# A change to a kernel

A Trainium2 kernel in raw Bass. Each change is traced through the code before it is run; then its result is given, and at the end why.

## The inputs

The reference program's inputs, by name, type and shape:

~~~text
x: float32 [2, 512, 1024]
ctx_4096: float32 [2, 1024, 1024]
L0_attn_Wqkv: float32 [1024, 768]
L0_attn_bqkv: float32 [768]
L0_attn_Wo: float32 [256, 1024]
L0_attn_bo: float32 [1024]
L0_xattn_x1_scale: float32 [1]
L0_xattn_x1_zp: float32 [1]
L0_xattn_x2_scale: float32 [1]
L0_xattn_x2_zp: float32 [1]
L0_ffn_c1_w: float32 [16, 1024]
L0_ffn_c2_w: float32 [3584, 16]
L0_ffn_w1: float32 [3584, 1024]
L0_ffn_w2t: float32 [3584, 1024]
~~~

## The kernel

This version passes the check below. Parts that the changes do not touch are left out, as marked.

~~~python
from contextlib import ExitStack
import concourse.bass as bass
from concourse import mybir
P = 128
F32 = mybir.dt.float32
F32R = mybir.dt.float32r
BF16 = mybir.dt.bfloat16
ALU = mybir.AluOpType
ACT = mybir.ActivationFunctionType
AX = mybir.AxisListType
KB = 1024
BANK = 512
U1_BANK = 4
# ... lines 14 to 20 stand in the diff
def job_order():
    both = lambda kind, a: [(kind, a, 0), (kind, a, 1)]
    jobs = both("T1", 0) + both("T1", 1) + both("T1", 2) + [("V", 0, 0)] + both("T1", 3)
    jobs += [("V", 0, 1), ("Q", 0, 0), ("R", 0), ("Q", 0, 1), ("R", 1), ("Q", 0, 2), ("Q", 0, 3), ("V", 1, 0)]
# ... lines 25 to 41 left out
PLAIN = 2
FIRST_ORDER = [(0, 0), (1, 0), (0, 1), (1, 1)]
PLAIN_ORDER = [(0, 1), (1, 1), (0, 0), (1, 0)]
FAST_ORDER = [(0, 0), (1, 1), (0, 1), (1, 0)]
C_BANK = {(0, 0): 4, (0, 1): 2, (1, 1): 1, (1, 0): 0}
FIRST_C_BANK = {(0, 0): 5, (1, 0): 0, (0, 1): 2, (1, 1): 1}
# ... lines 48 to 53 stand in the diff
def nth(*job):
    return JOBS.index(job)
def last_in(b):
# ... lines 57 to 59 left out
def nth_chain(rnd, t):
    return next(n for n, (r, first, count) in enumerate(CHAINS) if r == rnd and first <= t < first + count)
def decoder_layer(nc, x_in, xT_in, ctx_in, wqkv, bqk, bv, wo, bo, s1, z1, s2, z2, c1, c2, w1, w2, out):
    D = x_in.shape[2]
    NT = x_in.shape[0]
    NB = 2
    TB = NT // NB
    KD = D // P
    HD = wqkv.shape[3]
    DC = HD // P
    RANK = c1.shape[2]
    SLOTS = P // RANK
    BLK = 64
    NG = c2.shape[0]
# ... lines 74 to 79 stand in the diff
    def at(name, kb, shape, dt):
        t = nc.alloc_sbuf_tensor_at(name, shape, dt, offset=base + int(kb * KB))
        size = 2 if dt == BF16 else 4
        for d in shape[1:]:
            size *= d
        assert base + int(kb * KB) + size <= nc.sbuf_usable_end, name
        return t
    x = at("x", 0, [P, NT, D], F32)
    xT_hi = [at(f"xT_hi{b}", 32 + 32 * b, [P, KD, SB], F32R) for b in range(NB)]
    xT_lo = [at(f"xT_lo{b}", 48 + 32 * b, [P, KD, SB], F32R) for b in range(NB)]
    xT_raw = at("xT_raw", 80, [P, KD, SB], F32)
# ... lines 91 to 117 left out
    H = KD // 2
    T_hi = {n: at(f"T{n}_hi", 96 + 16 * i, [P, H, SB], F32R) for i, n in enumerate((1, 2, 4))}
    T_lo = {n: at(f"T{n}_lo", 104 + 16 * i, [P, H, SB], F32R) for i, n in enumerate((1, 2, 4))}
    h_hi = at("h_hi", 144, [P, GJ, NT * P], F32R)
    h_lo = at("h_lo", 152, [P, GJ, NT * P], F32R)
    w2_hi = at("w2_hi", 160, [P, GJ, D], F32R)
    w2_lo = at("w2_lo", 168, [P, GJ, D], F32R)
    lo_r11, lo_r12, lo_r21, lo_r22, cut_tmp, lo_A11, lo_S1, slot0, slot1, slot2 = (
        at(n, 176 + 2 * i, [P, H, P], F32R) for i, n in enumerate((
            "lo_r11", "lo_r12", "lo_r21", "lo_r22", "cut_tmp", "lo_A11", "lo_S1", "slot0", "slot1", "slot2")))
    r11, r12, r21, r22, tmp = (at(n, 176 + 2 * i, [P, H, P], F32) for i, n in enumerate((
        "r11", "r12", "r21", "r22", "tmp")))
    raws = (r11, r12, r21, r22)
    T_raw = {n: at(f"T{n}_raw", 104 + 16 * i, [P, H, SB], F32) for i, n in enumerate((1, 2, 4))}
    T_raw[3] = at("T3_raw", 80, [P, H, SB], F32)
    T3_part = at("T3_part", 64, [P, H, SB], F32)
# ... lines 134 to 139 stand in the diff
    bo_b = at("bo_b", 200, [P, D], F32)
    bv_b = at("bv_b", 204, [P, HD], F32)
    smalls = [206.0]
    def small(name, shape, dt):
        t = at(name, smalls[0], shape, dt)
        size = 2 if dt == BF16 else 4
        for d in shape[1:]:
            size *= d
        smalls[0] += (size + 31) // 32 * 32 / KB
# ... lines 149 to 155 stand in the diff
    order = small("order", [P, BLK], BF16)
    stats = small("stats", [P, NT, 12], F32)
    sdev = small("sdev", [P, NT], F32)
    mv = small("mv", [P, NT, 2], F32)
    rstd = small("rstd", [P, NT], F32)
    nmr = small("nmr", [P, NT], F32)
# ... lines 162 to 164 left out
    smax = small("smax", [P, NT], F32)
    nbias = small("nbias", [P, NT], F32)
    qmul = small("qmul", [P, NT], F32)
    qadd = small("qadd", [P, NT], F32)
    psum_row = small("psum_row", [P, NT], F32)
    q1_sum = small("q1_sum", [P, NT], F32)
# ... lines 171 to 176 left out
    with ExitStack() as ctx:
        banks = ctx.enter_context(nc.psum_tensor("bank", [P, 8 * BANK], F32))
        bank = [banks[:, i * BANK:(i + 1) * BANK] for i in range(8)]
# ... lines 180 to 184 left out
        q1T_bank = bank[7][:, :].bitcast(BF16)
        def sem(name):
            return ctx.enter_context(nc.semaphore(name))
        x_loaded = [sem(f"x_loaded{t}") for t in range(NT)]
# ... lines 189 to 196 left out
        r_loaded = [sem(f"r_loaded{i}") for i in range(4)]
        w2_loaded = [sem(f"w2_loaded{j}") for j in range(2)]
        stored = sem("stored")
# ... lines 200 to 205 stand in the diff
        hi_done = sem("hi_done")
        bank_free = sem("bank_free")
        vec = sem("vec")
# ... lines 209 to 234 left out
        q1T_done = sem("q1T_done")
# ... lines 236 to 249 left out
        comb_done = sem("comb_done")
        w2_hi_done = sem("w2_hi_done")
        w2_lo_done = sem("w2_lo_done")
# ... lines 253 to 259 stand in the diff
        pick_ready = sem("pick_ready")
        prod_done = sem("prod_done")
        p1_copied = sem("p1_copied")
        sum_done = sem("sum_done")
        hid_done = sem("hid_done")
# ... lines 265 to 268 left out
        def job_bank(*job):
            return bank[nth(*job) % RING]
# ... lines 271 to 274 left out
        def token_pair(p, h):
            return (slice(None), slice(4 * h, 4 * h + 4), slice(2 * p * P, 2 * (p + 1) * P))
        def on_act(rnd, t):
            return rnd == 2 or rnd == 1 and t < TB
        def nth_var(rnd, t):
            return t if rnd == 1 else TB + t
        def value_halves(b, i):
# ... lines 282 to 288 stand in the diff
            return (g - PLAIN) * 7 + 4 * PLAIN
        def fast(g, per, n):
            return (g - PLAIN) * per + (n + 1)
        def summed(g, name):
            return fast(g, len(SUMS), SUMS.index(name))
        def c_order(g):
            if isinstance(g, int) and g < PLAIN:
                return PLAIN_ORDER if g else FIRST_ORDER
            return FAST_ORDER
        def tile_order(g):
            first = isinstance(g, int) and g == 0
            return list(range(NT)) if first else list(range(TB, NT)) + list(range(TB))
        def c_bank(g, r, b):
            first = isinstance(g, int) and g == 0
            return (FIRST_C_BANK if first else C_BANK)[r, b]
        def pair_order(g):
            swapped = isinstance(g, int) and 0 < g < PLAIN
            return (2, 3, 0, 1) if swapped else (0, 1, 2, 3)
        def unit_banks(g):
            return FIRST_BANKS if isinstance(g, int) and g == 0 else UNIT_BANKS
        def last_unit_on(g, b):
            return max(p for p in range(NU) if unit_banks(g)[p] == b)
        def xT_block(a, b):
            return xT_hi[b][:, H * a:H * a + H, :], xT_lo[b][:, H * a:H * a + H, :]
        B11, B12, B21, B22 = xT_block(0, 0), xT_block(0, 1), xT_block(1, 0), xT_block(1, 1)
# ... lines 314 to 320 stand in the diff
            def load_x(*tiles):
                for t in tiles:
                    sp.dma_start(x[:, t, :], x_in[t]).then_inc(x_loaded[t], 16)
            def load_W(i, *halves):
                for h in halves:
                    k = slice(h * KD // 2, (h + 1) * KD // 2)
                    sp.dma_start(W_raw[:, i, k, :], wqkv[i][:, k, :]).then_inc(W_loaded[i][h], 16)
# ... lines 328 to 331 left out
            for dst, src in ((bqk_s[:, :], bqk), (bv_b[:, :], bv.partition_broadcast(P)),
                             (bo_b[:, :], bo.partition_broadcast(P))):
                sp.dma_start(dst, src).then_inc(bias_loaded, 16)
# ... lines 335 to 337 left out
            sp.dma_start(xT_raw[:, :, :], xT_in).then_inc(xT_loaded, 16)
            for i, src in enumerate((s1, z1, s2, z2)):
                sp.dma_start(qp[:, i:i + 1], src.partition_broadcast(P)).then_inc(qp_loaded, 16)
            sp.wait_ge(mm_done, nth("Q", 0, 3) + 1)
            for i in range(NB * KD):
                if i >= 4:
                    sp.wait_ge(q2_done, i - 3)
                sp.dma_start(ctx_slot[i % 4], ctx_in[i]).then_inc(ctx_loaded[i % 4], 16)
            def load_r(g, i):
                r, a = divmod(i, 2)
                sp.dma_start(raws[i][:, :, :].rearrange("p k m -> p (k m)"),
                             w1[g * GJ + r][:, a * BANK:(a + 1) * BANK]).then_inc(r_loaded[i], 16)
            def load_w2(g, j):
                sp.dma_start(w2_raw[:, j, :], w2[g * GJ + j]).then_inc(w2_loaded[j], 16)
            def load_c2(g):
                for i in range(SLOTS):
                    sp.dma_start(c2_raw[RANK * i:RANK * (i + 1), :], c2[g]).then_inc(c2_loaded, 16)
            sp.wait_ge(mm_done, nth("V", 1, 1) + 1)
            sp.dma_start(c1_raw[:, :, :], c1).then_inc(c1_loaded, 16)
            sp.wait_ge(mm_done, nth("O", 1, 1) + 1)
            for i in range(4):
                load_r(0, i)
            for j in range(GJ):
                load_w2(0, j)
            sp.wait_ge(mm_done, nth("CB", 1, 1) + 1)
# ... lines 363 to 379 stand in the diff
                t = tile_order(NG - 1)[p // 2]
                sp.wait_ge(unit_added, (NG - 1) * NU + p + 1)
                sp.dma_start(out[t], x[:, t, :]).then_inc(stored, 16)
            t = tile_order(NG - 1)[NT - 1]
            for n in range(2):
                c = slice(n * BANK, (n + 1) * BANK)
                sp.wait_ge(unit_added, (NG - 1) * NU + NU - 1 + n)
                sp.dma_start(out[t][:, c], x[:, t, c]).then_inc(stored, 16)
            sp.wait_ge(stored, 16 * (NT + 1))
        @block.gpsimd
        def _(pool):
            nc.gpsimd.memset(id_f[:, :], 0.0).then_inc(ident_zeroed, 1)
            pool.wait_ge(ident_zeroed, 1)
            nc.gpsimd.affine_select(out=id_f[:, :], in_=id_f[:, :], compare_op=ALU.not_equal, fill=1.0,
                                    base=0, pattern=[[-1, P]], channel_multiplier=1).then_inc(ident_ready, 1)
            for n, i in enumerate(W_ORDER):
                for h in range(2):
# ... lines 397 to 401 left out
                    nc.gpsimd.tensor_tensor(W_lo[:, i, k, :], W_raw[:, i, k, :], W_hi[:, i, k, :].bitcast(F32),
                                            ALU.subtract).then_inc(W_lo_done, 1)
            pool.wait_ge(bias_loaded, 48)
            def add_bo(*tiles):
                for t in tiles:
# ... lines 407 to 410 left out
                    nc.gpsimd.tensor_tensor(x[:, t, :], x[:, t, :], bo_b[:, :], ALU.add).then_inc(bo_added, 1)
            def lo_xT(p):
                for h in range(2):
                    pool.wait_ge(xT_hi_done, 2 * p + h + 1)
                    at_pair = token_pair(p, h)
                    nc.gpsimd.tensor_tensor(xT_lo[1][at_pair], xT_raw[at_pair], xT_hi[1][at_pair].bitcast(F32),
                                            ALU.subtract).then_inc(xT_lo_done, 1)
# ... lines 418 to 422 left out
            def add_q2(b, i):
                if i == 1:
                    if b == 0:
                        pool.wait_ge(bo_added, NT)
# ... lines 427 to 431 left out
                add = q2_sum[b][:, :].bitcast(F32) if i > 1 else q2[b][:, 0, :]
                nc.gpsimd.tensor_tensor(q2_sum[b][:, :], add, q2[b][:, i, :],
                                        ALU.add).then_inc(q2_summed if i == KD - 1 else summing, 1)
            def cut_Wo():
                pool.wait_ge(Wo_hi_done, 1)
                nc.gpsimd.tensor_tensor(Wo_lo[:, :, :], Wo_raw[:, :, :], Wo_hi[:, :, :].bitcast(F32),
                                        ALU.subtract).then_inc(Wo_lo_done, 1)
            def convert_ctx(*tiles):
                for i in tiles:
# ... lines 441 to 443 left out
                    nc.gpsimd.tensor_scalar(q2[i // KD][:, i % KD, :], ctx_slot[i % 4], -(ROUND + CENTRE), 1.0,
                                            ALU.add, ALU.mult).then_inc(q2_done, 1)
# ... lines 446 to 463 left out
            nc.gpsimd.tensor_tensor(odd, c1_wide.to_broadcast([P, KD, SLOTS // 2, RANK]), odd.bitcast(F32),
                                    ALU.subtract).then_inc(c1_done, 1)
            for i in range(1, KD):
                add_q2(1, i)
            def add_corr(t):
                pool.wait_ge(normed, TB + t + 1)
                pool.wait_ge(bank_free, nth("CB", t // TB, 1) + 1)
                nc.gpsimd.tensor_tensor(x[:, t, :], x[:, t, :], corr[:, t // TB, :], ALU.add).then_inc(corr_added, 1)
            def norm3(t):
# ... lines 473 to 475 left out
                nc.gpsimd.tensor_scalar(xn3[t % 4][:, :], x[:, t, :], rstd[:, t:t + 1], nmr[:, t:t + 1], ALU.mult,
                                        ALU.add).then_inc(normed3, 1)
            def lo_A(g, i, raw, hi, lo):
                pool.wait_ge(A_hi_done, cuts_before(g) + (i + 1))
                nc.gpsimd.tensor_tensor(lo[:, :, :], raw[:, :, :], hi[:, :, :].bitcast(F32), ALU.subtract).then_inc(A_lo_done, 1)
            def lo_w2(g, j):
                pool.wait_ge(w2_hi_done, g * GJ + (j + 1))
                nc.gpsimd.tensor_tensor(w2_lo[:, j, :], w2_raw[:, j, :], w2_hi[:, j, :].bitcast(F32), ALU.subtract).then_inc(w2_lo_done, 1)
# ... lines 484 to 486 left out
            def T_step(dst, a, b, op, half):
                k = slice(2 * half, 2 * half + 2)
                a, b = (v[:, k, :].bitcast(F32) for v in (a, b))
                nc.gpsimd.tensor_tensor(dst[:, k, :], a, b, op).then_inc(T_summing, 1)
# ... lines 491 to 496 left out
            def sum_T2(half):
                T_step(T_raw[2], B22[0], T_raw[1], ALU.subtract, half)
                T_step(T_raw[2], T_raw[2], B22[1], ALU.add, half)
            def sum_T4(half):
                T_step(T_raw[4], B21[0], T_raw[2], ALU.subtract, half)
                T_step(T_raw[4], T_raw[4], B21[1], ALU.add, half)
            def sum_T3(half):
                T_step(T3_part, B22[0], B12[0], ALU.subtract, half)
                T_step(T3_part, T3_part, B22[1], ALU.add, half)
                T_step(T_raw[3], T3_part, B12[1], ALU.subtract, half)
            def lo_T(n, half):
                pool.wait_ge(T_hi_done, 2 * (1, 2, 4, 3).index(n) + half + 1)
                k = slice(2 * half, 2 * half + 2)
                nc.gpsimd.tensor_tensor(T_lo[n][:, k, :], T_raw[n][:, k, :], T_hi[n][:, k, :].bitcast(F32),
                                        ALU.subtract).then_inc(T_lo_done, 1)
            plain_lo(0, 0)
# ... lines 513 to 519 stand in the diff
                plain_lo(0, i)
            for t in range(6, NT):
                norm3(t)
            lo_w2(0, 0)
            lo_w2(0, 1)
            pool.wait_ge(bank_free, NJ)
            pool.wait_ge(mm_done, nth("XA", NT - 1, 1) + 1)
# ... lines 527 to 537 left out
            lo_w2(1, 0)
            lo_w2(1, 1)
            lo_T(2, 0)
            lo_T(2, 1)
            pool.wait_ge(hid_done, 4 * (PLAIN - 1) + 2)
# ... lines 543 to 545 left out
            lo_T(4, 1)
            lo_T(3, 0)
            lo_T(3, 1)
# ... lines 549 to 554 stand in the diff
                combine(g, 0, tmp, r21, r22, ALU.add)
                lo_A(g, 0, r11, slot0, lo_A11)
                lo_A(g, 1, tmp, slot1, lo_S1)
                combine(g, 1, tmp, tmp, r11, ALU.subtract)
                combine(g, 2, r21, r11, r21, ALU.subtract)
                pool.wait_ge(r_loaded[1], g * 16 + 16)
# ... lines 561 to 571 stand in the diff
                n = nth_chain(rnd, t)
                s = slice(t, t + CHAINS[n][2])
                if on_act(rnd, t):
                    act.wait_ge(var_done, nth_var(rnd, s.stop - 1) + 1)
                else:
                    act.wait_ge(mv_done, s.stop if rnd == 0 else NT + s.stop - TB)
# ... lines 578 to 586 left out
            def norm(rnd, t):
# ... lines 588 to 594 left out
                dst = xn[:, t % 2, :]
                mul, add = (qmul, qadd) if rnd == 1 else (rstd, nmr)
# ... lines 597 to 617 left out
            def hi_Q(b, c):
# ... lines 619 to 621 left out
                dst = (q_hi if c < DC else k_hi)[b]
                nc.scalar.activation(dst[:, c % DC, :], job_bank("Q", b, c)[:, :], ACT.Identity,
                                     bias=bqk_s[:, c:c + 1], scale=1.0).then_inc(hi_done, 1)
            def hi_V(b, i):
# ... lines 626 to 628 left out
                if (b, i) == (0, 0):
                    for s, pv in enumerate(value_halves(0, 0)):
                        last = nc.scalar.activation(v_hi[0][:, s, :], pv, ACT.Copy)
                    last.then_inc(hi_done, 1)
# ... lines 633 to 657 left out
            def copy_q1T(t):
                act.wait_ge(q1T_done, t + 1)
# ... lines 660 to 663 left out
            def centre_q1(t):
# ... lines 665 to 669 left out
                if t >= 4:
                    act.wait_ge(q1T_done, t - 3)
# ... lines 672 to 675 left out
            def plain_hi(g, i):
                if i == 0:
                    if g == 0:
                        act.wait_ge(mm_done, nth("O", 1, 1) + 1)
                    else:
                        act.wait_ge(hid_done, 4 * g)
                act.wait_ge(r_loaded[i], 16 * g + 16)
                hi_A(g, i, raws[i], (slot0, slot1, slot2, cut_tmp)[i])
            def hi_w2(g, j):
                act.wait_ge(w2_loaded[j], g * 16 + 16)
                if isinstance(g, int) and g == 0:
                    act.wait_ge(mm_done, nth("XA", NT - 1, 1) + 1)
                nc.scalar.activation(w2_hi[:, j, :], w2_raw[:, j, :], ACT.Copy).then_inc(w2_hi_done, 1)
            def hi_T_sum(n, half):
                act.wait_ge(T_summing, {1: 3, 2: 8, 4: 12, 3: 17}[n] + {1: 3, 2: 2, 4: 2, 3: 3}[n] * half)
# ... lines 691 to 697 stand in the diff
                    act.wait_ge(mm_done, nth("U", 0) + 1)
                else:
                    act.wait_ge(u1_done, 1)
                nc.scalar.activation(u_stack[:, b * SB:(b + 1) * SB], u_bank[b][:, :], ACT.Copy).then_inc(u_hi_done, 1)
            def hi_h(g, r, b):
                if isinstance(g, int) and g < PLAIN:
# ... lines 704 to 709 stand in the diff
                f(*a, 0)
                f(*a, 1)
            act.wait_ge(eps_ready, 1)
# ... lines 713 to 838 left out
            act.wait_ge(score_done, PAIRS)
# ... lines 840 to 847 left out
            hi_w2(1, 0)
            hi_w2(1, 1)
# ... lines 850 to 852 left out
            with act.Fori(PLAIN, NG) as g:
                act.wait_ge(hid_done, g * 4)
                act.wait_ge(r_loaded[0], g * 16 + 16)
                hi_A(g, 0, r11, slot0)
                act.wait_ge(comb_done, fast(g, 4, 0))
                hi_A(g, 1, tmp, slot1)
                act.wait_ge(comb_done, fast(g, 4, 1))
                hi_A(g, 2, tmp, slot2)
# ... lines 861 to 874 stand in the diff
                for c in FAST_ORDER[1:]:
                    hi_h(g, *c)
        @block.vector
        def _(dve):
# ... lines 879 to 892 left out
            def mean_of(rnd, kind, t):
                dve.wait_ge(bank_free, nth(kind, t, 1) + 1)
                nc.vector.tensor_scalar(mean32[rnd][:, t:t + 1], row_sum[rnd][:, t:t + 1], -1.0 / (32 * D), None,
                                        ALU.mult).then_inc(mean_ready, 1)
            def norm_scale(rnd, t):
# ... lines 898 to 907 left out
                if rnd == 1:
                    nc.vector.tensor_scalar(qmul[:, s], rstd_ps[:, s], inv1, None, ALU.mult)
                    link(nc.vector.scalar_tensor_tensor(nmr_ps[:, s], mean, minus, rstd_ps[:, s], ALU.mult, ALU.mult))
                    nc.vector.tensor_scalar(qadd[:, s], nmr_ps[:, s], inv1, qp[:, 1:2], ALU.mult,
                                            ALU.add).then_inc(rstd_ready, 1)
                else:
                    nc.vector.reciprocal(rstd[:, s], root[:, s])
                    nc.vector.scalar_tensor_tensor(nmr[:, s], mean, minus, rstd_ps[:, s], ALU.mult,
                                                   ALU.mult).then_inc(rstd_ready, 1)
# ... lines 917 to 924 left out
            def norm_xT(p):
# ... lines 926 to 929 left out
                for h in range(2):
                    part = xT_raw[token_pair(p, h)]
                    link(nc.vector.tensor_tensor(part, part, scale, ALU.mult))
                    last = nc.vector.tensor_tensor(part, part, shift, ALU.add)
                    if h == 0:
                        last.then_inc(xT_normed, 1)
# ... lines 936 to 942 left out
            def lo_V(b, i):
                dve.wait_ge(mm_done, nth("V", b, i) + 1)
                if (b, i) == (0, 0):
                    for pv in value_halves(0, 0):
                        last = nc.vector.tensor_tensor(pv, pv, bv_b[:, :], ALU.add)
                    last.then_inc(vbias_added, 1)
                    dve.wait_ge(hi_done, nth_hi("V", 0, 0) + 1)
                    for s, pv in enumerate(value_halves(0, 0)):
                        last = nc.vector.tensor_tensor(v_lo[0][:, s, :], pv, v_hi[0][:, s, :].bitcast(F32), ALU.subtract)
# ... lines 952 to 954 left out
                nc.vector.tensor_tensor(
                    pv, pv, bv_b[:, :].rearrange("p (o d) -> p o d", o=1).to_broadcast([P, 2, HD]),
                    ALU.add).then_inc(vbias_added, 1)
# ... lines 958 to 960 left out
            def maxima(b):
                for i in range(TB):
# ... lines 963 to 965 left out
                    nc.vector.tensor_scalar(nbias[:, n:n + 1], smax[:, n:n + 1], -SCALE, None,
                                            ALU.mult).then_inc(nbias_ready, 1)
# ... lines 968 to 982 left out
            def add_WO(t):
                dve.wait_ge(bo_added, t + 1)
                dve.wait_ge(mm_done, nth("WO", t, 1) + 1)
                if on_act(1, t):
                    nc.vector.scalar_tensor_tensor(x[:, t, :], job_pair("WO", t), pinv[:, t:t + 1], x[:, t, :], ALU.mult,
                                                   ALU.add, accum_out=row_sum[1][:, t:t + 1]).then_inc(bank_free, 2)
                    mean_of(1, "WO", t)
                else:
                    nc.vector.scalar_tensor_tensor(x[:, t, :], job_pair("WO", t), pinv[:, t:t + 1], x[:, t, :], ALU.mult,
                                                   ALU.add).then_inc(bank_free, 2)
            def round_ctx(i):
                r = ctx_slot[i % 4]
                dve.wait_ge(ctx_scaled, i + 1)
                nc.vector.tensor_scalar(r, r, QMAX, ROUND, ALU.min, ALU.add).then_inc(ctx_rounded, 1)
            def round_q1(t):
                r = xn[:, t % 2, :]
                dve.wait_ge(normed, TB + t + 1)
                nc.vector.tensor_scalar(r, r, QMAX, ROUND, ALU.min, ALU.add).then_inc(q1_rounded, 1)
# ... lines 1001 to 1005 left out
            def row_biases():
                dve.wait_ge(q1_done, NT)
                nc.vector.tensor_scalar(rowbias[:, :], q1_sum[:, :], rb_mul, rb_add, ALU.mult,
                                        ALU.add).then_inc(rowbias_ready, 1)
# ... lines 1010 to 1025 left out
            def cut_c2(g, off=0):
                dve.wait_ge(c2_loaded, g * (16 * SLOTS) + 16 * SLOTS)
                half = slice(P // 2, P)
                link(nc.vector.tensor_copy(c2_stack[:, :], c2_raw[:, :]), off)
                nc.vector.tensor_tensor(c2_stack[half, :], c2_raw[half, :], c2_stack[half, :].bitcast(F32),
                                        ALU.subtract).then_inc(c2_done, 1)
            def late_c2():
                half = slice(P // 2, P)
                dve.wait_ge(c2_hi_done, 1)
                nc.vector.tensor_tensor(c2_stack[half, :], c2_raw[half, :], c2_stack[half, :].bitcast(F32),
                                        ALU.subtract).then_inc(c2_done, 1)
# ... lines 1037 to 1043 stand in the diff
                first = cmax[:, :].rearrange("p (b o) -> p b o", o=1).to_broadcast(wide)
                dve.wait_ge(score_done, g * PAIRS + (n + 1))
                link(nc.vector.tensor_reduce(bmax[:, :], sc, AX.X, ALU.max), off)
# ... lines 1047 to 1053 stand in the diff
                nc.vector.scalar_tensor_tensor(h_lo[:, r, s], bank[c_bank(g, r, b)][:, :], 0.0,
                                               h_hi[:, r, s].bitcast(F32), ALU.max, ALU.subtract).then_inc(h_lo_done, 1)
            def add_sum(dst, src, part):
# ... lines 1057 to 1085 stand in the diff
                c = slice(n * BANK, (n + 1) * BANK)
                dve.wait_ge(unit_done, g * NU + (p + 1))
                if isinstance(g, int) and g == 0:
                    if p == 0:
                        dve.wait_ge(rowbias_ready, 1)
                        dve.wait_ge(normed3, NT)
                    nc.vector.scalar_tensor_tensor(x[:, t, c], bank[unit_banks(g)[p]][:, :], rowbias[:, t:t + 1],
                                                   x[:, t, c], ALU.add, ALU.add).then_inc(unit_added, 1)
                else:
                    nc.vector.tensor_tensor(x[:, t, c], bank[unit_banks(g)[p]][:, :], x[:, t, c],
                                            ALU.add).then_inc(unit_added, 1)
# ... lines 1097 to 1134 left out
            nc.vector.scalar_tensor_tensor(rb_add, rb_mul, float(D), d1, ALU.mult, ALU.mult).then_inc(qp_ready, 1)
# ... lines 1136 to 1147 left out
            nc.vector.tensor_copy(id_b[:, :], id_f[:, :]).then_inc(id_b_ready, 1)
# ... lines 1149 to 1158 left out
            nc.vector.tensor_scalar(ones_r[:, :], id_f[:, :], 0.0, 1.0, ALU.mult, ALU.add).then_inc(ones_r_ready, 1)
# ... lines 1160 to 1210 left out
            cut_c2(0)
            row_biases()
            dve.wait_ge(order_ready, 1)
# ... lines 1214 to 1221 stand in the diff
            lo_h(0, 1, 0)
            pick_first(0, 2)
            pick_first(0, 3)
            dve.wait_ge(score_done, PAIRS)
# ... lines 1226 to 1251 left out
            for g in range(1, PLAIN):
                unit_sums(g - 1)
                dve.wait_ge(score_done, g * PAIRS + PAIRS)
# ... lines 1255 to 1261 left out
            with dve.Fori(PLAIN, NG - 1) as g:
                off = (g - PLAIN) * links
                dve.wait_ge(score_done, g * PAIRS + PAIRS)
# ... lines 1265 to 1273 left out
        def _(pe):
# ... lines 1275 to 1280 left out
            def split_mm(dst, pairs, between=lambda n: None, open_ended=False):
                for n, ((ah, al), (bh, bl)) in enumerate(pairs):
# ... lines 1283 to 1285 left out
                    last = nc.tensor.matmul(dst, al, bh, start=False, stop=n == len(pairs) - 1 and not open_ended)
                return last
            def transpose_norm(rnd, t):
# ... lines 1289 to 1292 left out
                for h in range(2):
                    job = ("T1" if rnd == 0 else "T3", t, h)
                    take_bank(*job)
                    for k in range(4):
                        c = slice((4 * h + k) * P, (4 * h + k + 1) * P)
                        src = xn3[t % 4][:, c] if rnd == 2 else xn[:, t % 2, c]
                        last = nc.tensor.transpose(job_bank(*job)[:, k * P:(k + 1) * P], src, id_f[:, :])
                    last.then_inc(mm_done, 1)
            def spread_rows(p):
                pe.wait_ge(rstd_ready, nth_chain(0, TB) + 1)
                take_bank("R", p)
                for s, rows in enumerate((rstd, nmr)):
                    for i in range(2):
                        t, c = TB + 2 * p + i, (2 * s + i) * P
                        last = nc.tensor.transpose(job_bank("R", p)[:, c:c + P],
                                                   rows[:, t:t + 1].to_broadcast([P, P]), id_f[:, :])
                last.then_inc(mm_done, 1)
            def first_values(between):
# ... lines 1311 to 1327 left out
                for s in range(2):
                    made("T1", s, 1)
                    for k in range(KD):
                        last = nc.tensor.matmul(out[s], xT_lo[0][:, k, cols[s]], W_hi[:, 2, k, :], start=False,
# ... lines 1332 to 1343 left out
            def project_v(b, i, halfway=lambda: None):
# ... lines 1345 to 1348 left out
                for s in range(2):
# ... lines 1350 to 1355 left out
                    last = split_mm(job_bank("V", b, i)[:, s * HD:(s + 1) * HD],
# ... lines 1357 to 1367 left out
            def transpose_probs(b, i):
                take_bank("PT", b, i)
                pe.wait_ge(exp_done, b * TB + i + 1)
                for k in range(TB):
                    last = nc.tensor.transpose(job_bank("PT", b, i)[:, k * P:(k + 1) * P],
# ... lines 1373 to 1401 left out
            def transpose_q1(t):
# ... lines 1403 to 1405 left out
                for k in range(KD):
                    last = nc.tensor.transpose(q1T_bank[:, k * P:(k + 1) * P], q1[:, t % 4, k * P:(k + 1) * P],
                                               id_b[:, :])
                last.then_inc(q1T_done, 1)
            def quantised_product(t):
# ... lines 1411 to 1415 left out
                for n in range(2):
                    take_bank("XA", t, n)
                    for k in range(KD):
                        last = nc.tensor.matmul(job_bank("XA", t, n)[:, :], q1T[:, t % 2, k, :],
                                                q2[t // TB][:, k, n * BANK:(n + 1) * BANK],
                                                start=k == 0, stop=k == KD - 1)
                    last.then_inc(mm_done, 1)
            def rank_projection(b):
# ... lines 1424 to 1429 left out
                for part in (xT_hi, xT_lo):
# ... lines 1431 to 1434 left out
                    for k in range(KD):
                        last = nc.tensor.matmul(u_bank[b][:, :], c1_cut[:, k].rearrange("p s r -> p (s r)"),
                                                part[b][:, k, :], start=k == 0 and part is xT_hi,
                                                stop=k == KD - 1 and part is xT_lo)
                last.then_inc(u1_done if b else mm_done, 1)
            def score_pair(g, n):
                if n == 0:
                    pe.wait_ge(c2_done, g + 1)
                if isinstance(g, int) and g == 0:
# ... lines 1444 to 1448 left out
                    if n >= 2:
                        pe.wait_ge(pick_ready, n - 1)
                else:
                    pe.wait_ge(pick_ready, g * PAIRS + (n - 1))
                for s in range(2):
                    t = 2 * pair_order(g)[n] + s
                    last = nc.tensor.matmul(score_bank[n % 2][:, s * GH:(s + 1) * GH], u_stack[:, t * P:(t + 1) * P],
                                            c2_stack[:, :], start=True, stop=True)
                last.then_inc(score_done, 1)
            def product(dst, hi, lo, B, first, closed=False, between=lambda n: None):
                B_hi, B_lo = B
                for k in range(H):
                    between(k)
                    nc.tensor.matmul(dst, hi[:, k, :], B_hi[:, k, :], start=first and k == 0, stop=False)
# ... lines 1463 to 1479 stand in the diff
                else:
                    before = g - 1
                    pe.wait_ge(unit_added, before * NU + (last_unit_on(before, b) + 1))
            def plain_hidden(g, r, b, between=lambda n: None, opened=False):
                dst = bank[c_bank(g, r, b)][:, :]
                if not opened:
                    hidden_bank(g, c_bank(g, r, b))
                for a in range(2):
                    i = 2 * r + a
                    pe.wait_ge(A_lo_done, cuts_before(g) + i + 1)
                    last = product(dst, (slot0, slot1, slot2, cut_tmp)[i], (lo_A11, lo_r12, lo_r21, lo_r22)[i], xT_block(a, b),
                                   a == 0 and not opened, a == 1 and opened, lambda k: between(H * a + k))
                if opened:
                    last.then_inc(hid_done, 1)
            def fast_hidden(g):
# ... lines 1495 to 1498 left out
                product(bank[0][:, :], slot0, lo_A11, B11, True, True).then_inc(prod_done, 1)
# ... lines 1500 to 1502 left out
                product(bank[2][:, :], slot1, lo_S1, (T_hi[1], T_lo[1]), True, True).then_inc(prod_done, 1)
                hidden_bank(g, 1)
                cut_ready(2)
                pe.wait_ge(T_lo_done, 4)
# ... lines 1507 to 1527 stand in the diff
                if b in banks[:p]:
                    before = max(q for q in range(p) if banks[q] == b)
                    pe.wait_ge(unit_added, g * NU + (before + 1))
                elif b in [c_bank(g, *c) for c in c_order(g)]:
                    pe.wait_ge(h_lo_done, g * 4 + ([c_bank(g, *c) for c in c_order(g)].index(b) + 1))
                elif b == 3 and not (isinstance(g, int) and g < PLAIN):
                    pe.wait_ge(sum_done, summed(g, "v22"))
# ... lines 1535 to 1538 left out
            def outputs(g, last_group=False):
                for p in range(NU):
# ... lines 1541 to 1546 left out
                    dst = bank[unit_banks(g)[p]][:, :]
                    for j in range(GJ):
                        if p == 0:
                            pe.wait_ge(w2_lo_done, g * GJ + (j + 1))
                        nc.tensor.matmul(dst, h_hi[:, j, m], w2_hi[:, j, c], start=j == 0, stop=False)
                        nc.tensor.matmul(dst, h_hi[:, j, m], w2_lo[:, j, c], start=False, stop=False)
                        last = nc.tensor.matmul(dst, h_lo[:, j, m], w2_hi[:, j, c], start=False, stop=j == GJ - 1)
                    last.then_inc(unit_done, 1)
# ... lines 1555 to 1619 left out
            score_pair(0, 0)
            score_pair(0, 1)
            transpose_norm(2, 6)
# ... lines 1623 to 1629 stand in the diff
            hidden_mask(0, 0, 1)
            hidden_mask(0, 1, 1)
            for g in range(1, PLAIN):
# ... lines 1633 to 1635 left out
                hidden_mask(g, *PLAIN_ORDER[0])
                hidden_mask(g, *PLAIN_ORDER[1])
                pe.wait_ge(pick_ready, g * PAIRS + PAIRS)
                for c in PLAIN_ORDER[2:]:
                    hidden_bank(g, c_bank(g, *c))
                    opening_mask(g, *c)
# ... lines 1642 to 1649 left out
def kernel(x, ctx_4096, L0_attn_Wqkv, L0_attn_bqkv, L0_attn_Wo, L0_attn_bo, L0_xattn_x1_scale, L0_xattn_x1_zp,
# ... lines 1651 to 1656 left out
    B, S, D = x.shape
    HD = D // 4
# ... lines 1659 to 1684 left out
~~~

## The check

Each version is built for the chip and then run in the instruction-level simulator with its race detector on. The run must end, and the outputs must be finite and agree with the reference within bounds. A version can fail by a data race, a semaphore race, a deadlock, NaN or inf, wrong values, a read of memory that it has not written, or a refusal by the build. The simulator fills memory that was never written with NaN and refuses most reads of bytes that still belong to an earlier tile. The race detector takes semaphore waits and drains, with what follows from them, as order. Queue order serves between TensorE's matmuls and transposes, except in the row-tile case below; on another engine it does not order a compute instruction's write after an earlier compute instruction's read, whatever the distance. It also counts as data races, when nothing orders them, two engines on one PSUM bank and 32-partition quadrant, reads included; two matmuls from different row tiles of one tiling mode into one bank and quadrant; and two Pool instructions in which different Q7 cores both read or both write the same 16 partitions, the cores being counted from each operand's start partition. A wait on an engine's compute instruction covers its earlier compute instructions. Most reads of SBUF or PSUM bytes last written under another tensor's name are refused, padding included.

## Change 1, to the kernel above

~~~diff
--- before.py
+++ after.py
@@ -14,7 +14,7 @@
 RING = 6
 EPS = 1e-5
 WARM = 44
-FLOOR = -2.0 ** 120
+PICK_STEP = 2.0 ** 120
 ROUND = 12582912.0
 QMAX = 255.0
 CENTRE = 128.0
@@ -48,6 +48,7 @@
 FIRST_BANKS = [3, 4, 5, 0, 2, 1, 3, 4, 5, 0, 2, 1, 3, 4, 5, 0]
 UNIT_BANKS = [5, 3, 4, 1, 2, 0, 5, 3, 4, 1, 2, 0, 5, 3, 4, 1]
 SUMS = ("u2", "u4", "c11", "u7", "v22", "c22", "c12", "c21")
+PRODS, MASKED = 3, 3
 CHAINS = [(0, 0, 1), (0, 1, 1), (0, 2, 2), (0, 4, 4), (1, 0, 2), (1, 2, 2), (1, 4, 2), (1, 6, 2), (2, 0, 2), (2, 2, 2), (2, 4, 2), (2, 6, 2)]
 W_ORDER = (2, 0, 1)
 HI_KINDS = ("T1", "Q", "V", "PT", "O", "T3")
@@ -74,6 +75,7 @@
     GH = c2.shape[2]
     GJ = GH // P
     SB = TB * P
+    PAIRS = NT // 2
     SCALE = 1.0 / 16.0
     assert (D, NT, HD, GH, SB, HD ** 0.5) == (1024, 8, 256, BANK // 2, BANK, 1 / SCALE)
     base = (nc.sbuf_base + 31) // 32 * 32
@@ -134,6 +136,8 @@
     w2_raw = at("w2_raw", 168, [P, GJ, D], F32)
     sums = at("sums", 144, [P, 2, GJ, NT * P], F32)
     pick = at("pick", 196, [P, NT, GH], BF16)
+    pick_pair = at("pick_pair", 196, [P, 2, 2, GH], BF16)
+    mask_T = [at("mask_T0", 198, [P, TB, GJ, P], BF16), at("mask_T1", 150, [P, TB, GJ, P], BF16)]
     u_stack = at("u_stack", 200, [P, NT * P], F32R)
     c2_raw = at("c2_raw", 204, [P, GH], F32)
     c2_stack = at("c2_stack", 205, [P, GH], F32R)
@@ -149,7 +153,6 @@
         return t
     id_f = small("id_f", [P, P], F32)
     id_b = small("id_b", [P, P], BF16)
-    floor_b = id_b
     bqk_s = small("bqk_s", [P, 2 * DC], F32)
     consts = small("consts", [P, 3], F32)
     eps, eps_root, uncentre = (consts[:, i:i + 1] for i in range(3))
@@ -200,6 +203,7 @@
         ident_zeroed = sem("ident_zeroed")
         ident_ready = sem("ident_ready")
         id_b_ready = sem("id_b_ready")
+        order_counted = sem("order_counted")
         order_ready = sem("order_ready")
         qp_ready = sem("qp_ready")
         mm_done = sem("mm_done")
@@ -253,7 +257,9 @@
         T_summing = sem("T_summing")
         T_hi_done = sem("T_hi_done")
         T_lo_done = sem("T_lo_done")
-        floor_ready = sem("floor_ready")
+        mask_loaded = [sem(f"mask_loaded{n}") for n in range(PAIRS)]
+        turning = sem("turning")
+        masked = sem("masked")
         c2_done = sem("c2_done")
         c2_hi_done = sem("c2_hi_done")
         score_done = sem("score_done")
@@ -282,7 +288,6 @@
             first, second = (bank[7], job_bank("V", b, i)) if (b, i) == (0, 0) else 2 * (job_bank("V", b, i),)
             return first[:, 0:HD], second[:, HD:2 * HD]
         NU = 2 * NT
-        PAIRS = NT // 2
         def cuts_before(g):
             if isinstance(g, int) and g < PLAIN:
                 return 4 * g
@@ -314,7 +319,11 @@
         T_hi[3], T_lo[3] = B12
         u7, u4 = sums[:, 0, 1, 0:SB], sums[:, 1, 1, 0:SB]
         u2, p1 = sums[:, 0, 0, SB:], sums[:, 1, 0, SB:]
-        v22 = sums[:, 1, 1, SB:]
+        u4_masked = p1
+        def mask_of(r, b):
+            return mask_T[b][:, :, r, :]
+        def by_tile(part):
+            return part.rearrange("p (t m) -> p t m", t=TB)
         block = ctx.enter_context(nc.Block())
         @block.sync
         def _(sp):
@@ -363,17 +372,33 @@
             load_c2(0)
             sp.wait_ge(c2_done, 1)
             load_c2(1)
-            def next_group(g, last):
+            def turn_mask(g, n):
+                sp.wait_ge(pick_ready, g * PAIRS + (n + 1))
+                sp.sem_inc(turning, 1)
+                half = slice(2 * (n % 2), 2 * (n % 2) + 2)
+                sp.dma_start_transpose(mask_T[n // 2][:, half, :, :].rearrange("p t r m -> p (t r) m"),
+                                       pick_pair[:, n % 2, :, :].rearrange("p t h -> p (t h)")
+                                       ).then_inc(mask_loaded[n], 16)
+            def next_group(g, last, masks=True):
                 sp.wait_ge(hid_done, g * 4 + 4)
                 for i in (2, 3, 0, 1):
                     load_r(g + 1, i)
                 if not last:
                     sp.wait_ge(c2_done, g + 2)
                     load_c2(g + 2)
+                if masks:
+                    sp.wait_ge(masked, fast(g + 1, MASKED, -1))
+                    turn_mask(g + 1, 0)
+                    turn_mask(g + 1, 1)
                 sp.wait_ge(unit_done, g * NU + NU)
                 for j in range(GJ):
                     load_w2(g + 1, j)
-            with sp.Fori(0, NG - 2) as g:
+                if masks:
+                    turn_mask(g + 1, 2)
+                    turn_mask(g + 1, 3)
+            for g in range(PLAIN - 1):
+                next_group(g, False, masks=False)
+            with sp.Fori(PLAIN - 1, NG - 2) as g:
                 next_group(g, False)
             next_group(NG - 2, True)
             for p in range(1, NU - 2, 2):
@@ -513,7 +538,9 @@
             for t in range(NT):
                 add_corr(t)
             nc.gpsimd.iota(order[:, :], pattern=[[-1, BLK]], base=BLK, channel_multiplier=0,
-                           allow_small_or_imprecise_dtypes=True).then_inc(order_ready, 1)
+                           allow_small_or_imprecise_dtypes=True).then_inc(order_counted, 1)
+            pool.wait_ge(order_counted, 1)
+            nc.gpsimd.tensor_scalar(order[:, :], order[:, :], PICK_STEP, 0.0, ALU.mult, ALU.add).then_inc(order_ready, 1)
             for t in range(6):
                 norm3(t)
             for i in range(1, 4):
@@ -549,6 +576,10 @@
             def combine(g, n, dst, a, b, op):
                 nc.gpsimd.tensor_tensor(dst[:, :, :], a[:, :, :], b[:, :, :], op).then_inc(comb_done, 1)
                 pool.wait_ge(comb_done, fast(g, 4, n))
+            def add_mask(g, dst, part, r, b):
+                for n in range(2):
+                    pool.wait_ge(mask_loaded[2 * b + n], (g - PLAIN) * 16 + 16)
+                nc.gpsimd.tensor_tensor(by_tile(dst), by_tile(part), mask_of(r, b), ALU.add).then_inc(masked, 1)
             with pool.Fori(PLAIN, NG) as g:
                 pool.wait_ge(r_loaded[2], g * 16 + 16)
                 pool.wait_ge(r_loaded[3], g * 16 + 16)
@@ -561,11 +592,17 @@
                 combine(g, 3, r11, r12, tmp, ALU.subtract)
                 lo_A(g, 2, tmp, slot2, cut_tmp)
                 lo_A(g, 3, r12, slot0, lo_r12)
+                lo_w2(g, 0)
                 lo_A(g, 4, r21, slot1, lo_r21)
-                lo_w2(g, 0)
+                pool.wait_ge(sum_done, summed(g, "u2"))
+                add_mask(g, p1, p1, 0, 0)
                 lo_A(g, 5, r11, slot2, lo_r11)
+                pool.wait_ge(sum_done, summed(g, "c11"))
+                add_mask(g, u4_masked, u4, 0, 1)
+                lo_A(g, 6, r22, slot0, lo_r22)
+                pool.wait_ge(sum_done, summed(g, "u7"))
+                add_mask(g, u7, u7, 1, 0)
                 lo_w2(g, 1)
-                lo_A(g, 6, r22, slot0, lo_r22)
         @block.scalar
         def _(act):
             def roots(rnd, t):
@@ -691,7 +728,7 @@
                 k = slice(2 * half, 2 * half + 2)
                 nc.scalar.activation(T_hi[n][:, k, :], T_raw[n][:, k, :], ACT.Copy).then_inc(T_hi_done, 1)
             def copy_p1(g):
-                act.wait_ge(prod_done, fast(g, 4, 0))
+                act.wait_ge(prod_done, fast(g, PRODS, 0))
                 nc.scalar.activation(p1, bank[0][:, :], ACT.Copy).then_inc(p1_copied, 1)
             def hi_u(b):
                 if b == 0:
@@ -704,6 +741,8 @@
                     act.wait_ge(hid_done, 4 * g + c_order(g).index((r, b)) + 1)
                 else:
                     act.wait_ge(sum_done, summed(g, f"c{r + 1}{b + 1}"))
+                    if (r, b) == (1, 1):
+                        act.wait_ge(masked, fast(g, MASKED, 1))
                 nc.scalar.activation(h_hi[:, r, b * SB:(b + 1) * SB], bank[c_bank(g, r, b)][:, :],
                                      ACT.Relu).then_inc(h_hi_done, 1)
             def both(f, *a):
@@ -861,14 +900,14 @@
                 copy_p1(g)
                 act.wait_ge(r_loaded[1], g * 16 + 16)
                 hi_A(g, 3, r12, slot0)
-                act.wait_ge(prod_done, fast(g, 4, 1))
+                hi_w2(g, 0)
+                act.wait_ge(prod_done, fast(g, PRODS, 1))
                 act.wait_ge(comb_done, fast(g, 4, 2))
                 hi_A(g, 4, r21, slot1)
-                hi_w2(g, 0)
-                act.wait_ge(prod_done, fast(g, 4, 2))
+                hi_w2(g, 1)
+                act.wait_ge(prod_done, fast(g, PRODS, 2))
                 act.wait_ge(comb_done, fast(g, 4, 3))
                 hi_A(g, 5, r11, slot2)
-                hi_w2(g, 1)
                 hi_h(g, 0, 0)
                 act.wait_ge(r_loaded[3], g * 16 + 16)
                 hi_A(g, 6, r22, slot0)
@@ -1037,7 +1076,9 @@
             def pick_first(g, n, off=0):
                 i = pair_order(g)[n]
                 sc = score_bank[n % 2][:, :].rearrange("p (b w) -> p b w", w=BLK)
-                pk = pick[:, 2 * i:2 * i + 2, :].rearrange("p t (b w) -> p (t b) w", w=BLK)
+                plain = isinstance(g, int) and g < PLAIN
+                pk = pick[:, 2 * i:2 * i + 2, :] if plain else pick_pair[:, n % 2, :, :]
+                pk = pk.rearrange("p t (b w) -> p (t b) w", w=BLK)
                 wide = [P, BANK // BLK, BLK]
                 od = order[:, :].rearrange("p (o w) -> p o w", o=1).to_broadcast(wide)
                 top = bmax[:, :].rearrange("p (b o) -> p b o", o=1).to_broadcast(wide)
@@ -1047,7 +1088,11 @@
                 link(nc.vector.tensor_tensor(sc, sc, top, ALU.is_equal), off)
                 link(nc.vector.tensor_tensor(sc, sc, od, ALU.mult), off)
                 link(nc.vector.tensor_reduce(cmax[:, :], sc, AX.X, ALU.max), off)
-                nc.vector.tensor_tensor(pk, sc, first, ALU.not_equal).then_inc(pick_ready, 1)
+                if not plain and n >= 2:
+                    dve.wait_ge(mask_loaded[n - 2], (g - PLAIN) * 16 + 16)
+                elif not plain and not (isinstance(g, int) and g == PLAIN):
+                    dve.wait_ge(mask_loaded[n + 2], (g - PLAIN) * 16)
+                nc.vector.tensor_tensor(pk, sc, first, ALU.subtract).then_inc(pick_ready, 1)
             def lo_h(g, r, b):
                 dve.wait_ge(h_hi_done, g * 4 + (c_order(g).index((r, b)) + 1))
                 s = slice(b * SB, (b + 1) * SB)
@@ -1057,29 +1102,33 @@
                 return nc.vector.tensor_tensor(dst, bank[src][:, :], part, ALU.add).then_inc(sum_done, 1)
             def make_u2(g):
                 dve.wait_ge(p1_copied, fast(g, 1, 0))
-                dve.wait_ge(prod_done, fast(g, 4, 2))
+                dve.wait_ge(prod_done, fast(g, PRODS, 2))
                 add_sum(u2, 1, p1)
                 dve.wait_ge(sum_done, summed(g, "u2"))
             def make_u4(g):
                 add_sum(u4, 2, u2)
             def make_c11(g):
                 dve.wait_ge(hid_done, g * 4 + 1)
+                dve.wait_ge(masked, fast(g, MASKED, 0))
                 add_sum(bank[4][:, :], 4, p1)
             def make_u7(g):
-                dve.wait_ge(prod_done, fast(g, 4, 3))
+                dve.wait_ge(hid_done, g * 4 + 2)
                 add_sum(u7, 3, u2)
             def make_v22(g):
-                dve.wait_ge(sum_done, summed(g, "u7"))
-                add_sum(v22, 3, u4)
+                add_sum(bank[1][:, :], 3, u4)
             def make_c12(g):
                 dve.wait_ge(hid_done, g * 4 + 3)
-                add_sum(bank[2][:, :], 2, u4)
+                dve.wait_ge(masked, fast(g, MASKED, 1))
+                add_sum(bank[2][:, :], 2, u4_masked)
             def make_c22(g):
-                dve.wait_ge(hid_done, g * 4 + 2)
                 dve.wait_ge(sum_done, summed(g, "v22"))
-                add_sum(bank[1][:, :], 1, v22)
+                for n in (2, 3):
+                    dve.wait_ge(mask_loaded[n], (g - PLAIN) * 16 + 16)
+                nc.vector.tensor_tensor(by_tile(bank[1][:, :]), by_tile(bank[1][:, :]), mask_of(1, 1),
+                                        ALU.add).then_inc(sum_done, 1)
             def make_c21(g):
                 dve.wait_ge(hid_done, g * 4 + 4)
+                dve.wait_ge(masked, fast(g, MASKED, 2))
                 add_sum(bank[0][:, :], 0, u7)
             def add_unit(g, p):
                 t, n = tile_order(g)[p // 2], p % 2
@@ -1214,8 +1263,6 @@
             pick_first(0, 0)
             lo_T(2, 6)
             lo_T(2, 7)
-            dve.wait_ge(q1T_done, NT)
-            nc.vector.tensor_scalar(floor_b[:, :], id_f[:, :], FLOOR, None, ALU.mult).then_inc(floor_ready, 1)
             pick_first(0, 1)
             lo_u(1)
             lo_h(0, 0, 0)
@@ -1463,17 +1510,17 @@
                     nc.tensor.matmul(dst, hi[:, k, :], B_lo[:, k, :], start=False, stop=False)
                     last = nc.tensor.matmul(dst, lo[:, k, :], B_hi[:, k, :], start=False, stop=closed and k == H - 1)
                 return last
-            def hidden_mask(g, r, b, alone=False):
+            def hidden_mask(g, r, b):
                 pe.wait_ge(pick_ready, g * PAIRS + (pair_order(g).index(2 * b + 1) + 1))
                 for i in range(TB):
                     last = nc.tensor.matmul(bank[c_bank(g, r, b)][:, i * P:(i + 1) * P],
-                                            pick[:, TB * b + i, r * P:(r + 1) * P], floor_b[:, :], start=alone,
-                                            stop=alone or i == TB - 1)
+                                            pick[:, TB * b + i, r * P:(r + 1) * P], id_b[:, :], start=False,
+                                            stop=i == TB - 1)
                 last.then_inc(hid_done, 1)
             def opening_mask(g, r, b):
                 for i in range(TB):
                     nc.tensor.matmul(bank[c_bank(g, r, b)][:, i * P:(i + 1) * P],
-                                     pick[:, TB * b + i, r * P:(r + 1) * P], floor_b[:, :], start=i == 0, stop=False)
+                                     pick[:, TB * b + i, r * P:(r + 1) * P], id_b[:, :], start=i == 0, stop=False)
             def hidden_bank(g, b):
                 if isinstance(g, int) and g == 0:
                     pe.wait_ge(bank_free, last_in(b) + 1)
@@ -1507,21 +1554,17 @@
                 product(bank[1][:, :], slot2, cut_tmp, (T_hi[2], T_lo[2]), True, True).then_inc(prod_done, 1)
                 hidden_bank(g, 4)
                 cut_ready(3)
-                product(bank[4][:, :], slot0, lo_r12, B21, True)
-                hidden_mask(g, 0, 0)
-                pe.wait_ge(sum_done, summed(g, "u4"))
-                hidden_mask(g, 1, 1, alone=True)
-                opening_mask(g, 0, 1)
-                pe.wait_ge(p1_copied, fast(g, 1, 0))
-                opening_mask(g, 1, 0)
+                product(bank[4][:, :], slot0, lo_r12, B21, True, True).then_inc(hid_done, 1)
                 hidden_bank(g, 3)
                 cut_ready(4)
                 pe.wait_ge(T_lo_done, 8)
-                product(bank[3][:, :], slot1, lo_r21, (T_hi[3], T_lo[3]), True, True).then_inc(prod_done, 1)
+                product(bank[3][:, :], slot1, lo_r21, (T_hi[3], T_lo[3]), True, True).then_inc(hid_done, 1)
                 cut_ready(5)
-                product(bank[2][:, :], slot2, lo_r11, B22, False, True).then_inc(hid_done, 1)
+                pe.wait_ge(sum_done, summed(g, "u4"))
+                product(bank[2][:, :], slot2, lo_r11, B22, True, True).then_inc(hid_done, 1)
                 cut_ready(6)
-                product(bank[0][:, :], slot0, lo_r22, (T_hi[4], T_lo[4]), False, True).then_inc(hid_done, 1)
+                pe.wait_ge(p1_copied, fast(g, 1, 0))
+                product(bank[0][:, :], slot0, lo_r22, (T_hi[4], T_lo[4]), True, True).then_inc(hid_done, 1)
             def take_unit_bank(g, p):
                 banks = unit_banks(g)
                 b = banks[p]
@@ -1623,7 +1666,6 @@
             transpose_norm(2, 7)
             plain_hidden(0, 1, 0)
             rank_projection(1)
-            pe.wait_ge(floor_ready, 1)
             plain_hidden(0, 0, 1, within({0: [(hidden_mask, 0, 0), (hidden_mask, 1, 0)],
                                           4: [(score_pair, 2)], 6: [(score_pair, 3)]}))
             plain_hidden(0, 1, 1)
~~~

### Trace

1. Hunks in order.
 - FLOOR becomes PICK_STEP = 2^120; PRODS and MASKED are added; PAIRS moves up.
 - New SBUF names are pick_pair (196 KiB), mask_T0 (198) and mask_T1 (150). floor_b and the v22 slice go, and u4_masked is p1.
 - Semaphores: order_counted, mask_loaded[4], turning and masked come; floor_ready goes.
 - SP gains turn_mask. next_group is a Python call for g=0 and a loop from g=1.
 - Pool scales `order`, gains add_mask, and reorders lo_w2 and lo_A.
 - ACT counts prod_done by 3, moves hi_w2, and hi_h(1,1) waits on masked.
 - DVE: pick is a subtract with new waits; v22 and c22 go into bank 1.
 - PE: fast-path masks go, hid_done counts four products, and plain masks use id_b.

2. Mask values. iota gives 64..1; times 2^120 the top is 2^126, finite and exact in bf16. Pool's in-place tensor_scalar follows `pool.wait_ge(order_counted, 1)`. `tensor_tensor(pk, sc, first, ALU.subtract)` gives 0 for the first winner, and for others between -2^120 and -64·2^120 = -2^126. The matmul against id_b moves each value once, and the other products are zero. Relu then gives 0, and h_lo = max(x, 0) - 0 = 0. The selection is the former one, with no inf.

3. id_b is now read unscaled. It is written before id_b_ready and used by transpose_q1 earlier on PE; nothing overwrites it now that floor_b is gone. The removed DVE wait `q1T_done, NT` preceded pick_first(0,1). That pick waits on score_done, and score_pair(0,0) follows the printed uses of q1T on PE as far as shown, so PE's order covers it.

4. Bytes. mask_T is 4·2·128·2 = 2 KiB each; pick_pair is 2·2·256·2 = 2 KiB. pick_pair is 196–198 (pick tiles 0–3) and mask_T0 198–200 (tiles 4–7). mask_T1 is 150–152. h_hi starts at 144 with (r,b) at 144 + 4r + 2b, so mask_T1 is h_hi(1,1), and also sums[:,0,1,SB:], which no name uses. Other aliases: u2 146–148 = h_hi(0,1); u7 148–150 = h_hi(1,0); p1 154–156 = h_lo(0,1); u4 156–158 = h_lo(1,0).

5. Does a transpose into mask_T0 for group 2 hit plain picks in use? next_group(1) first waits hid_done ≥ 8, after every group 1 mask matmul. masked ≥ 0 is trivial there. For group 3 it waits masked ≥ 3, covering add_mask (0,0) and (1,0), the only readers of mask_T0. mask_T1 is written after unit_done g·16+16, so h_hi(1,1) has been read by the matmuls, and c22 precedes them.

6. Does hi_h(1,1) destroy mask_T1 early? Its readers are add_mask(…,0,1), the second masked, and c22. hi_h waits `sum_done` for c22 and `masked, fast(g, MASKED, 1)` = 3(g-2)+2. Both readers are done.

7. pick_pair reuse. pick n=2 overwrites half 0 after mask_loaded[0] ≥ 16(g-2)+16. The next group's n=0 waits mask_loaded[2] ≥ 16(g-2), for group 3 that is 16. For group 2 the overwritten tiles were read by PE before score_pair(2,·), and pick waits score_done. Each mask_loaded has one transfer in flight, and the next turn_mask waits for a pick_ready that follows the older waits, so no count can be filled by another DMA.

8. Transpose shape. Source is [128, 512] bf16, columns (t, r, q); destination [128, 4, 128], index (t r), with token last. This gives mask_T[q, t, r, token], matching bank rows as hidden units. Pair n goes to mask_T[n//2], tiles 2(n%2)…; pair_order for g ≥ 2 is 0,1,2,3. The Trainium skill limits a DMA transpose to HWDGE, two-byte data and an SBUF destination, and warns against two transposing streams; SP is the only one printed.

9. Arithmetic. p1 is masked after u2 has read it, and c11 waits masked 1. u4_masked overwrites p1 after sum_done c11; c12 waits masked 2. u7 is masked in place and c21 waits masked 3. v22 takes unmasked u4, and c22 adds mask_of(1,1). Signs and (r,b) pairs agree.

10. Banks. v22 writes bank 1, which u2 read; make_u2 ends with its wait. c22 waits v22. PE reuses bank 1 only after h_lo_done and bank 3 after v22. The bank 2 product now waits sum_done u4 and bank 0 waits p1_copied, both with start=True. Each DVE op has one PSUM input. prod_done counts banks 0, 2, 1; hid_done counts 4, 3, 2, 0. make_u7 waits hid_done 4g+2, matching bank 3.

11. Does v22 read u4 unordered? `make_u4` has no wait after it, and make_v22 lost its sum_done u7 wait. masked 1 follows u2 only, and hid_done 1 and 2 do not pass through u4. Between u4 and v22 the SUMS order places c11 and u7, two whole-bank DVE instructions. The Trainium skill states that one intervening DVE op removes the stale same-engine read. If lo_h(0,0) stands between c11 and v22, its h_hi_done also implies c11's sum_done; the call order is left out. This is a read after a write, and off TensorE the check takes only waits and drains, with what follows from them, as order. It stays a moderate suspicion without a failure shown.

12. Cycle test, group g. Pool: lo_A3, lo_w2(0), lo_A4, u2 wait, masks 0 and 1, lo_A5, c11 wait, mask (0,1), lo_A6, u7 wait, mask (1,0), lo_w2(1). ACT: hi_A3, hi_w2(0), hi_A4, hi_w2(1), hi_A5, hi_h(0,0), hi_A6. hi_w2 needs load_w2, hence unit_done(g-1) and picks 0 and 1; none needs ACT's later work. u2 needs prod 3, that is lo_A2. c11 needs bank 4 (lo_A3) and masked 1. hi_A6 needs c11; lo_A6 needs mask_loaded[2], [3], issued after unit_done(g-1) and picks 2 and 3. pick 2 needs mask_loaded[0], issued after masked of g-1, which c21 of g-1 already required. Every edge points backwards.

13. SP at g=0 still issues load_c2(2) before group 2 scores. `turning` has no waiter printed, so it holds nothing up.

14. In-place Pool ops cover all partitions on the same cores. slot0 rewritten by hi_A6 follows c11, hence hid_done 1; slot1 follows prod 2 and slot2 follows prod 3.

15. Weighing. Aliases, counts and arithmetic close. The riskiest new access is the mask_T1 transpose over h_hi(1,1), closed by `sp.wait_ge(unit_done, g * NU + NU)` and hi_h's `masked` wait. The remaining doubt is u4 into v22 without a printed wait, which would be a data race. The forecast is a pass.

Verdict before the run: it passes the check (chance of passing: 68 in 100).

### Result

The version passed the check. It also gave the right result on a Trainium2 chip.

## Why change 1 passed

A near version failed with a semaphore race:

~~~text
SemaphoreRace: DVE (I-1929) waits for semaphore $188 mask_loaded0 >= 16, which can be met by SP (I-319) (incremented it to 16) and also by SP (I-323) (incremented it to 32): on hardware the wait may pass after either.
~~~

From that version to this one (the hunks that bear on the fault; 6 others are left out):

~~~diff
--- before.py
+++ after.py
@@ -739,4 +742,6 @@
                 else:
                     act.wait_ge(sum_done, summed(g, f"c{r + 1}{b + 1}"))
+                    if (r, b) == (1, 1):
+                        act.wait_ge(masked, fast(g, MASKED, 1))
                 nc.scalar.activation(h_hi[:, r, b * SB:(b + 1) * SB], bank[c_bank(g, r, b)][:, :],
                                      ACT.Relu).then_inc(h_hi_done, 1)
@@ -1118,5 +1123,6 @@
             def make_c22(g):
                 dve.wait_ge(sum_done, summed(g, "v22"))
-                dve.wait_ge(mask_loaded[1], (g - PLAIN) * 32 + 32)
+                for n in (2, 3):
+                    dve.wait_ge(mask_loaded[n], (g - PLAIN) * 16 + 16)
                 nc.vector.tensor_tensor(by_tile(bank[1][:, :]), by_tile(bank[1][:, :]), mask_of(1, 1),
                                         ALU.add).then_inc(sum_done, 1)
~~~

The riskiest place is the transpose of picks into `mask_T`, whose completions release `pick_pair` for the next picks and the masks for Pool and DVE. A DMA's increment of 16 arrives in parts from up to 16 engines, so two transposes in flight on one semaphore can fill each other's counts (Trainium skill, DMA page).

The near version kept two transposes on one semaphore: its `make_c22` waited `mask_loaded[1], (g - PLAIN) * 32 + 32`. `turn_mask(g + 1, 0)` and `turn_mask(g + 1, 1)` go out with no wait for the first's completion between them, and a DVE wait, in a line left out here, asked for 16. The message says exactly this: `mask_loaded0 >= 16` can be met by the SP increment to 16 and also by the one to 32. The wait could pass with the first transpose's bytes still being read.

Here `.then_inc(mask_loaded[n], 16)` gives each pair its own semaphore, with `(g - PLAIN) * 16 + 16` at the readers. The next transpose on the same semaphore is issued a group later, after `pick_ready` of that group. For pairs 0 and 1 that pick waited on pair n + 2's count of the group before through `mask_loaded[n + 2]`, and `masked` covers the earlier `mask_loaded[0]` and `[1]`. Hence one increment at a time.

The diff from the near version also adds hi_h's `masked` wait; the message does not concern it.

The trace in hindsight. The forecast was right. Step 7 decided it: "Each mask_loaded has one transfer in flight". The simulator result settles step 11's open doubt, u4 into v22, for the checker; the chip run gave right values. Step 11 rested on the left-out call order of the `make_` functions, and step 3 partly on left-out PE lines.

To carry over. When several DMAs can be in flight on one queue, check that each one that is waited for singly has its own completion semaphore, and that the next DMA on that semaphore is issued only after the readers of the previous count have waited, or after a wait for the previous DMA's completion.
